# A change to a kernel

A Trainium2 kernel in raw Bass. Each change is traced through the code before it is run; then its result is given, and at the end why.

## The inputs

From the reference program:

~~~python
kernel_name = 'mk_seq_preln_d4_jaxref_r8_87b3b8'
~~~

The reference program's inputs, by name, type and shape:

~~~text
L0_attn_x: float32 [1, 2048, 128]
L0_attn_Wq: float32 [128, 128]
L0_attn_bq: float32 [128]
L0_attn_Wk: float32 [128, 128]
L0_attn_bk: float32 [128]
L0_attn_Wv: float32 [128, 128]
L0_attn_bv: float32 [128]
L0_attn_Wo: float32 [128, 128]
L0_attn_bo: float32 [128]
L0_ffn_W1: float32 [512, 128]
L0_ffn_W2: float32 [128, 512]
L0_ffn_ln_g: float32 [128]
L0_ffn_ln_b: float32 [128]
L0_ffn_router_W: float32 [64, 128]
L0_ffn_router_b: float32 [64]
L0_ffn_raw_U: float32 [64, 128]
L0_ffn_raw_V: float32 [64, 128]
L0_ffn_gamma: float32 [1, 1, 128]
L1_attn_Wq: float32 [128, 128]
L1_attn_bq: float32 [128]
L1_attn_Wk: float32 [128, 128]
L1_attn_bk: float32 [128]
L1_attn_Wv: float32 [128, 128]
L1_attn_bv: float32 [128]
L1_attn_Wo: float32 [128, 128]
L1_attn_bo: float32 [128]
L1_ffn_w1: float32 [128, 512]
L1_ffn_b1: float32 [512]
L1_ffn_w2: float32 [512, 128]
L1_ffn_b2: float32 [128]
L2_attn_Wq: float32 [128, 1024]
L2_attn_Wk: float32 [128, 256]
L2_attn_Wv: float32 [128, 256]
L2_attn_Wo: float32 [1024, 128]
L2_ffn_gate_w: float32 [128, 8]
L2_ffn_w1: float32 [8, 128, 512]
L2_ffn_b1: float32 [8, 512]
L2_ffn_w2: float32 [8, 512, 128]
L2_ffn_b2: float32 [8, 128]
L2_ffn_gamma: float32 [128]
L2_ffn_beta: float32 [128]
L3_attn_w_att_val: float32 [16, 8, 8]
L3_attn_wv_w: float32 [128, 128]
L3_attn_wv_b: float32 [128]
L3_attn_out_w: float32 [128, 128]
L3_attn_out_b: float32 [128]
L3_ffn_norm_scale: float32 [128]
L3_ffn_gate_w: float32 [128, 8]
L3_ffn_gate_b: float32 [8]
L3_ffn_mlp1_w: float32 [8, 128, 512]
L3_ffn_mlp1_b: float32 [8, 512]
L3_ffn_mlp2_w: float32 [8, 256, 128]
L3_ffn_mlp2_b: float32 [8, 128]
~~~

## The kernel

This version passes the check below. Parts that the changes do not touch are left out, as marked.

~~~python
from contextlib import ExitStack
import numpy as np
import concourse.bass as bass
from concourse import mybir
ALU = mybir.AluOpType
ACT = mybir.ActivationFunctionType
AX = mybir.AxisListType
F32 = mybir.dt.float32
F16 = mybir.dt.float16
P = 128
S = 2048
H = 16
CW = 512
CH = S // CW
TT = S // P
# ... lines 16 to 285 left out
def narrow_attention(nc, psum, name, xn, x, ident16, q_all, k_all, v_ext, q_dram, k_dram, wv, wo, bo, bv,
                     inv_dram):
    G = H // 4
    UNITS = G * CH
    STEPS = UNITS * TT
    LEAD = 4
    OFF = TT + LEAD
    PV_LAG = 2
    SLOTS = 3
# ... lines 295 to 299 left out
    with ExitStack() as ctx:
# ... lines 301 to 309 left out
        probs = sb("probs", [P, SLOTS * 4, CW])
# ... lines 311 to 341 left out
        for s in range(STEPS + 1):
            p = s + OFF
            if s < STEPS:
# ... lines 345 to 347 left out
            if s < STEPS and s > G * TT and s % (G * TT) in Y_STEPS:
# ... lines 349 to 412 left out
        def _(pe):
# ... lines 414 to 439 left out
            def pv(s, half):
                g, c, kt = unit_of(s)
                if half == 0:
                    pe.wait_ge(ring_taken, entry["score", s, J_ORDER[3]] + 1)
                    if kt == 0:
                        after(pe, o_copied, s // TT)
                at = slice(half * CW // 2, (half + 1) * CW // 2)
                for j in range(4):
                    mm = nc.tensor.matmul(psum[32 * j:32 * j + 32, O_BANK, at], v_ext[:, kt, 4 * g + j, :],
                                          probs[:, 4 * (s % SLOTS) + j, at], start=kt == 0 and half == 0,
                                          stop=kt == TT - 1 and half == 1)
                if half == 1:
                    mm.then_inc(pv_done, 1)
# ... lines 453 to 466 left out
            for p in range(STEPS + OFF + PV_LAG):
# ... lines 468 to 472 left out
                if p < STEPS:
# ... lines 474 to 478 left out
                if 0 <= s < STEPS:
# ... lines 480 to 483 left out
                if s >= PV_LAG:
                    pv(s - PV_LAG, 0)
                if p < STEPS:
                    max_pair(p, 2)
                if 0 <= s < STEPS:
                    score(s, 0)
                    score(s, 1)
                if s >= PV_LAG:
                    pv(s - PV_LAG, 1)
                if p % TT == 1 and 1 <= p // TT <= UNITS:
                    turn(p // TT - 1)
                if G * TT < s < STEPS and s % (G * TT) in Y_STEPS:
# ... lines 496 to 499 left out
        def _(act):
# ... lines 501 to 513 left out
            def copy_out(u):
                g, c, kt = unit_of(u * TT)
                act.wait_ge(pv_done, (u + 1) * TT)
                nc.scalar.copy(o_sb[:, c % 2, g, :], psum[:, O_BANK, :]).then_inc(o_copied, 1)
# ... lines 518 to 523 left out
            for s in range(STEPS + PV_LAG):
                if s < STEPS:
                    for j in J_ORDER:
                        act.wait_ge(ring_ready, entry["score", s, j] + 1)
                        if j == J_ORDER[0]:
                            after(act, pv_done, s - SLOTS + 1)
                        nc.scalar.activation(probs[:, 4 * (s % SLOTS) + j, :], psum[:, bank(("score", s, j)), :],
# ... lines 531 to 534 left out
                if G * TT < s < STEPS and s % (G * TT) in Y_STEPS:
                    add_bias(s // (G * TT) - 1, Y_STEPS.index(s % (G * TT)))
                if s >= PV_LAG and (s - PV_LAG) % TT == TT - 1:
                    copy_out((s - PV_LAG) // TT)
# ... lines 539 to 541 left out
        def _(dve):
# ... lines 543 to 564 left out
            for p in range(STEPS):
# ... lines 566 to 646 left out
                    sp.dma_start(part[other, g, :], part[own, g, :]).then_inc(twin_in, 16)
            sp.wait_ge(twin_in, 16 * 4 * KJ)
        @block.tensor
        def _(pe):
            pe.wait_ge(w_in, 16 * len(loads))
            pe.wait_ge(squares_ready, 1)
            for first in range(0, J, 4):
                last = min(first + 4, J)
                mm = nc.tensor.matmul(psum[:, first // 4, 0:(last - first) * P], mean_w[:, :],
                                      squares[:, first:last, :], start=True, stop=True)
            mm.then_inc(norms_ready, 1)
            pe.wait_ge(weights_ready, 4)
            for t, (n, c) in enumerate(tiles):
                after(pe, turned_done, t - 1)
                x_c = xn[:, c * CW:(c + 1) * CW]
                nc.tensor.matmul(psum[:, t % 2, :], w[:, n, :], x_c, start=True, stop=True)
                nc.tensor.matmul(psum[:, 2 + t % 2, :], w_turned[:, n, :], x_c, start=True,
                                 stop=True).then_inc(proj_ready, 1)
        @block.scalar
        def _(act):
            act.wait_ge(w_in, 16 * len(loads))
            nc.scalar.activation(squares[:, :, :], w[:, :, :], ACT.Square).then_inc(squares_ready, 1)
            act.wait_ge(step, 2)
            nc.scalar.activation(bound[:, :], bound[:, :], ACT.Sqrt, scale=2.0 * P * P).then_inc(root_ready, 1)
            for t in range(len(tiles)):
                act.wait_ge(value_ready, t + 1)
                for rows, dst in places(t, q_hi, k_hi):
                    nc.scalar.copy(dst, value[rows, t % R, :]).then_inc(high_ready, 1)
        @block.vector
        def _(dve):
            done = [0]
            def link(ins):
                done[0] += 1
                ins.then_inc(step, 1)
                dve.wait_ge(step, done[0])
            dve.wait_ge(norms_ready, 1)
            nc.vector.reduce_max(bound[:, 0:1], psum[:, 0:2, :], AX.XY).then_inc(step, 1)
            nc.vector.reduce_max(bound[:, 1:2], psum[:, 2, 0:KJ * P], AX.X).then_inc(step, 1)
            done[0] = 2
            dve.wait_ge(root_ready, 1)
            link(nc.vector.tensor_scalar(inverse[:, :], bound[:, :], 1e-15, None, ALU.max))
            link(nc.vector.reciprocal(power[:, :], inverse[:, :]))
            link(nc.vector.tensor_scalar(unit[:, :].bitcast(mybir.dt.uint32), power[:, :].bitcast(mybir.dt.uint32),
                                         0x7F800000, None, ALU.bitwise_and))
            link(nc.vector.tensor_scalar(factor[:, :], unit[:, :], QK_BOUND, None, ALU.mult))
            link(nc.vector.tensor_tensor(both[:, :], factor[:, 0:1], factor[:, 1:2], ALU.mult))
            link(nc.vector.reciprocal(exp_scale[:, :], both[:, :]))
            link(nc.vector.tensor_scalar(exp_scale[:, :], exp_scale[:, :], 0.125, None, ALU.mult))
            for t in (w, w_turned):
                for k, at in ((0, slice(0, QJ)), (1, slice(QJ, J))):
                    nc.vector.tensor_scalar(t[:, at, :], t[:, at, :], factor[:, k:k + 1], None,
                                            ALU.mult).then_inc(weights_ready, 1)
            dve.wait_ge(tables_in, 32)
            def turn(t):
                at = slice(tiles[t][1] * CW, (tiles[t][1] + 1) * CW)
                dve.wait_ge(proj_ready, t + 1)
                after(dve, value_ready, t - R + 1)
                nc.vector.tensor_tensor(by_cos[:, t % R, :], psum[:, t % 2, :], cos[:, at], ALU.mult)
                nc.vector.tensor_tensor(by_sin[:, t % R, :], psum[:, 2 + t % 2, :], sin[:, at],
                                        ALU.mult).then_inc(turned_done, 1)
            def low(t):
                for k, ((rows, high), (rows, dst)) in enumerate(zip(places(t, q_hi, k_hi), places(t, q_lo, k_lo))):
                    dve.wait_ge(high_ready, parts_through(t) + k + 1)
                    nc.vector.tensor_tensor(dst, value[rows, t % R, :], high, ALU.subtract).then_inc(low_ready, 1)
            for t in range(len(tiles)):
                turn(t)
                if t >= LOW_LAG:
                    low(t - LOW_LAG)
            for t in range(len(tiles) - LOW_LAG, len(tiles)):
                low(t)
        @block.gpsimd
        def _(pool):
            for t in range(len(tiles)):
                pool.wait_ge(turned_done, t + 1)
                after(pool, low_ready, parts_through(t - R + 1))
                nc.gpsimd.tensor_tensor(value[:, t % R, :], by_cos[:, t % R, :], by_sin[:, t % R, :],
                                        ALU.add).then_inc(value_ready, 1)
def wide_attention(nc, psum, name, xn, x, ident16, q_hi, q_lo, k_hi, k_lo, exp_scale, wv, wo, inv_dram):
    G = H // 4
    UNITS = G * CH
# ... lines 727 to 739 stand in the diff
        sem = stage_semaphores(nc, ctx, name)
        w_v = sb("w_v", [P, 2 * P])
        w_o = sb("w_o", [P, 2 * G, P])
        v_all = sb("v_all", [P, TT, 2 * P])
        probs = sb("probs", [P, SLOTS * 4, CW])
        row_unit = sb("row_unit", [P, P], F16)
        ones = sb("ones", [P, 32])
        tile_max = sb("tile_max", [P, 2, 4, 4, CH])
        neg_max = sb("neg_max", [P, 16])
        max_parts = sb("max_parts", [P, 32], F16)
        max_rows = sb("max_rows", [32, 2, P], F16)
        m_rows = sb("m_rows", [P, 2, CW], F16)
        sums = sb("sums", [P, 4, CW])
        sum_sb = sb("sum_sb", [P, CW])
        sums_t = sb("sums_t", [P, 16])
        inverse = sb("inverse", [P, 16])
        inverse_all = sb("inverse_all", [P, 2, CW])
        o_sb = sb("o_sb", [P, 2, CW])
        y_sb = sb("y_sb", [P, CW])
        w_in = sem("w_in")
        consts_set = sem("consts_set")
        ring_ready = sem("ring_ready")
        ring_taken = sem("ring_taken")
        max_ready = sem("max_ready")
        max_taken = sem("max_taken")
        neg_step = sem("neg_step")
        parts_ready = sem("parts_ready")
        rows_in = sem("rows_in")
        pv_done = sem("pv_done")
        dve_added = sem("dve_added")
        pool_added = sem("pool_added")
        o_copied = sem("o_copied")
        sums_in = sem("sums_in")
        inverse_ready = sem("inverse_ready")
        inverse_out = sem("inverse_out")
        inverse_in = sem("inverse_in")
        scaled = sem("scaled")
        x_ready = sem("x_ready")
        order = [("v", t, 0) for t in range(TT)] + [("turn", 0, 0)]
        for s in range(STEPS):
            p = s + OFF
            order += [("score", s, j) for j in J_ORDER]
            if p % TT == 1 and 2 <= p // TT <= UNITS:
                order.append(("turn", p // TT - 1, 0))
            if s % TT == SUM_STEP and s > TT:
                order.append(("sum", s // TT - 1, 0))
            if s % TT == Y_STEP and s > TT:
                order.append(("y", s // TT - 1, 0))
        order += [("sum", UNITS - 1, 0), ("y", UNITS - 1, 0)]
        entry = {key: n for n, key in enumerate(order)}
        def bank(key):
            return S_BANK + entry[key] % S_BANKS
        def unit_of(s):
            u = s // TT
            return u % G, u // G, s % TT
        def adds_through(s):
            return 2 * (s // TT * (TT - 1) + s % TT) if s >= 0 else 0
        block = ctx.enter_context(nc.Block())
        @block.sync
        def _(sp):
            sp.dma_start(w_v[:, :], wv).then_inc(w_in, 16)
            sp.dma_start(w_o[:, :, :], wo).then_inc(w_in, 16)
            def put_rows(u):
                sp.wait_ge(ring_taken, entry["turn", u, 0] + 1)
                for part in range(2):
                    sp.dma_start(m_rows[part:P:32, u % 2, :],
                                 max_rows[part * 16:part * 16 + 16, u % 2, :]).then_inc(rows_in, 16)
            def put_sums(u):
                sp.wait_ge(ring_taken, entry["sum", u, 0] + 1)
                after(sp, inverse_ready, u)
                sp.dma_start(sums_t[:, :], sum_sb[0:P:32, :]).then_inc(sums_in, 16)
            def put_inverse(u):
                sp.wait_ge(inverse_ready, u + 1)
                sp.dma_start(inv_dram[u].rearrange("j (a t) -> (j a) t", t=16), inverse[:, :]).then_inc(inverse_out, 16)
                sp.wait_ge(inverse_out, 16 * (u + 1))
                after(sp, scaled, 2 * u)
                for j in range(4):
                    sp.dma_start(inverse_all[64 * (j % 2):64 * (j % 2) + 64, j // 2, :],
                                 inv_dram[u, j, :].partition_broadcast(64)).then_inc(inverse_in, 16)
            put_rows(0)
# ... lines 820 to 825 left out
        def _(pe):
            PRODUCTS = ((q_hi, k_hi), (q_lo, k_hi), (q_hi, k_lo))
            def max_pair(p, j0):
                g, c, i = unit_of(p)
                qt, kc = i // CH, i % CH
                for t in (0, 1):
                    after(pe, max_taken, 4 * p + j0 + t - M_BANKS + 1)
                for k, (q, key) in enumerate(PRODUCTS):
                    for t in (0, 1):
                        j = J_ORDER[j0 + t]
                        rows = slice(64 * (j % 2), 64 * (j % 2) + 64)
                        mm = nc.tensor.matmul(psum[:, (4 * p + j0 + t) % M_BANKS, :],
                                              q[rows, 2 * g + j // 2, c * CW + qt * P:c * CW + qt * P + P],
                                              key[rows, g, kc * CW:kc * CW + CW], start=k == 0, stop=k == 2)
                        if k == 2:
                            mm.then_inc(max_ready, 1)
            def claim(key):
                after(pe, ring_taken, entry[key] - S_BANKS + 1)
            def score_pair(s, j0):
                g, c, kt = unit_of(s)
                for j in J_ORDER[j0:j0 + 2]:
                    claim(("score", s, j))
                for k, (q, key) in enumerate(PRODUCTS):
                    for j in J_ORDER[j0:j0 + 2]:
                        rows = slice(64 * (j % 2), 64 * (j % 2) + 64)
                        nc.tensor.matmul(psum[:, bank(("score", s, j)), :], key[rows, g, kt * P:kt * P + P],
                                         q[rows, 2 * g + j // 2, c * CW:c * CW + CW], start=k == 0, stop=False)
                for j in J_ORDER[j0:j0 + 2]:
                    rows = slice(32 * j, 32 * j + 2)
                    nc.tensor.matmul(psum[:, bank(("score", s, j)), :], row_unit[rows, :], m_rows[rows, s // TT % 2, :],
                                     start=False, stop=True).then_inc(ring_ready, 1)
            def turn(u):
                pe.wait_ge(parts_ready, u + 1)
                claim(("turn", u, 0))
                nc.tensor.transpose(psum[0:32, bank(("turn", u, 0)), 0:P // 2].bitcast(F16), max_parts[:, :],
                                    ident16[:, :]).then_inc(ring_ready, 1)
            def pv(s):
                g, c, kt = unit_of(s)
                pe.wait_ge(ring_taken, entry["score", s, J_ORDER[3]] + 1)
                if kt == 0:
                    after(pe, o_copied, 2 * (s // TT))
                for j in range(4):
                    at = 64 * (j % 2)
                    mm = nc.tensor.matmul(psum[at:at + 64, O_BANK + j // 2, :], v_all[:, kt, 64 * g:64 * g + 64],
                                          probs[:, 4 * (s % SLOTS) + j, :], start=kt == 0, stop=kt == TT - 1)
                mm.then_inc(pv_done, 1)
            def sum_up(u):
                pe.wait_ge(dve_added, adds_through(u * TT + TT - 1))
                pe.wait_ge(pool_added, adds_through(u * TT + TT - 1))
                claim(("sum", u, 0))
                for j in range(4):
                    mm = nc.tensor.matmul(psum[32 * j:32 * j + 32, bank(("sum", u, 0)), :], ones[:, :], sums[:, j, :],
                                          start=True, stop=True)
                mm.then_inc(ring_ready, 1)
            def y(u):
                g = u % G
                pe.wait_ge(scaled, 2 * (u + 1))
                claim(("y", u, 0))
                for b in range(2):
                    mm = nc.tensor.matmul(psum[:, bank(("y", u, 0)), :], w_o[:, 2 * g + b, :], o_sb[:, b, :],
                                          start=b == 0, stop=b == 1)
                mm.then_inc(ring_ready, 1)
            pe.wait_ge(consts_set, 2)
            for p in range(STEPS + OFF + PV_LAG):
                s = p - OFF
                if p < STEPS:
                    max_pair(p, 0)
                if p < TT:
                    if p == 0:
                        pe.wait_ge(w_in, 32)
                    claim(("v", p, 0))
                    nc.tensor.matmul(psum[:, bank(("v", p, 0)), 0:2 * P], xn[:, p * P:(p + 1) * P], w_v[:, :],
                                     start=True, stop=True).then_inc(ring_ready, 1)
                if 0 <= s < STEPS:
                    if s % TT == 0:
                        pe.wait_ge(rows_in, 32 * (s // TT + 1))
                    score_pair(s, 0)
                if p < STEPS:
                    max_pair(p, 2)
                if 0 <= s < STEPS:
# ... lines 906 to 913 stand in the diff
                    y(s // TT - 1)
            sum_up(UNITS - 1)
            y(UNITS - 1)
        @block.scalar
        def _(act):
            def copy_rows(u):
                act.wait_ge(ring_ready, entry["turn", u, 0] + 1)
                after(act, rows_in, 32 * (u - 1))
                nc.scalar.copy(max_rows[:, u % 2, :],
                               psum[0:32, bank(("turn", u, 0)), 0:P // 2].bitcast(F16)).then_inc(ring_taken, 1)
            def copy_sums(u):
                act.wait_ge(ring_ready, entry["sum", u, 0] + 1)
                after(act, sums_in, 16 * u)
                nc.scalar.copy(sum_sb[:, :], psum[:, bank(("sum", u, 0)), :]).then_inc(ring_taken, 1)
            def copy_y(u):
                act.wait_ge(ring_ready, entry["y", u, 0] + 1)
                after(act, x_ready, u)
                nc.scalar.copy(y_sb[:, :], psum[:, bank(("y", u, 0)), :]).then_inc(ring_taken, 1)
            def copy_out(u):
                act.wait_ge(pv_done, (u + 1) * TT)
                for b in range(2):
                    nc.scalar.copy(o_sb[:, b, :], psum[:, O_BANK + b, :]).then_inc(o_copied, 1)
            for t in range(TT):
                act.wait_ge(ring_ready, entry["v", t, 0] + 1)
                nc.scalar.copy(v_all[:, t, :], psum[:, bank(("v", t, 0)), 0:2 * P]).then_inc(ring_taken, 1)
            copy_rows(0)
            for s in range(STEPS + PV_LAG):
                if s < STEPS:
                    for j in J_ORDER:
                        act.wait_ge(ring_ready, entry["score", s, j] + 1)
                        if j == J_ORDER[0] and s >= SLOTS:
                            old = s - SLOTS
                            act.wait_ge(pv_done, old + 1)
                            last = old + 1 if old % TT == 0 else old
                            act.wait_ge(dve_added, adds_through(last))
                            act.wait_ge(pool_added, adds_through(last))
                        nc.scalar.activation(probs[:, 4 * (s % SLOTS) + j, :], psum[:, bank(("score", s, j)), :],
                                             ACT.Exp, scale=exp_scale).then_inc(ring_taken, 1)
                p = s + OFF
                if p % TT == 1 and 2 <= p // TT <= UNITS:
                    copy_rows(p // TT - 1)
                if TT < s < STEPS and s % TT == SUM_STEP:
# ... lines 956 to 963 stand in the diff
            u, kt = s // TT, s % TT
            if kt == 0:
                return
            if kt == 1 and u:
                eng.wait_ge(ring_ready, entry["sum", u - 1, 0] + 1)
            eng.wait_ge(ring_taken, entry["score", s, j] + 1)
            if kt > 1:
                eng.wait_ge(added, adds_through(s - 1) - 1 + j % 2)
            before = probs[:, 4 * ((s - 1) % SLOTS) + j, :] if kt == 1 else sums[:, j, :]
            engine.tensor_tensor(sums[:, j, :], before, probs[:, 4 * (s % SLOTS) + j, :], ALU.add).then_inc(added, 1)
        @block.vector
        def _(dve):
            def take_max(p, t):
                i = p % TT
                j, n = J_ORDER[t], 4 * p + t
                dve.wait_ge(max_ready, n + 1)
                nc.vector.tensor_reduce(tile_max[:, (p // TT) % 2, j, i // CH, i % CH:i % CH + 1],
                                        psum[:, n % M_BANKS, :], AX.X, ALU.max).then_inc(max_taken, 1)
            def split_max(u):
                dve.wait_ge(max_taken, 4 * TT * (u + 1))
                nc.vector.tensor_reduce(neg_max[:, :], tile_max[:, u % 2, :, :, :].rearrange("p j q c -> p (j q) c"),
                                        AX.X, ALU.max, negate=True).then_inc(neg_step, 1)
                dve.wait_ge(neg_step, 2 * u + 1)
                if u:
                    dve.wait_ge(ring_ready, entry["turn", u - 1, 0] + 1)
                nc.vector.tensor_scalar(max_parts[:, 0:16], neg_max[:, :], 1.0 / MAX_UNIT, None,
                                        ALU.mult).then_inc(neg_step, 1)
                dve.wait_ge(neg_step, 2 * u + 2)
                nc.vector.scalar_tensor_tensor(max_parts[:, 16:32], neg_max[:, :], 1.0 / MAX_UNIT,
                                               max_parts[:, 0:16], ALU.mult, ALU.subtract).then_inc(parts_ready, 1)
            def invert(u):
                dve.wait_ge(sums_in, 16 * (u + 1))
                after(dve, inverse_out, 16 * u)
                nc.vector.reciprocal(inverse[:, :], sums_t[:, :]).then_inc(inverse_ready, 1)
            for p in range(STEPS + OFF + 1):
                s = p - OFF
                if p < STEPS:
                    for t in range(4):
                        take_max(p, t)
                    if p % TT == TT - 1:
                        split_max(p // TT)
                if 1 <= s <= STEPS:
                    for j in (0, 1):
                        add_up(dve, nc.vector, s - 1, j, dve_added)
                if TT < s < STEPS and s % TT == INVERT_STEP:
                    invert(s // TT - 1)
            invert(UNITS - 1)
        @block.gpsimd
        def _(pool):
            def scale_out(u):
                pool.wait_ge(inverse_in, 64 * (u + 1))
                pool.wait_ge(o_copied, 2 * (u + 1))
                for b in range(2):
                    nc.gpsimd.tensor_tensor(o_sb[:, b, :], o_sb[:, b, :], inverse_all[:, b, :],
                                            ALU.mult).then_inc(scaled, 1)
            def add_y(u):
                pool.wait_ge(ring_taken, entry["y", u, 0] + 1)
                at = slice(u // G * CW, (u // G + 1) * CW)
                after(pool, x_ready, u)
                nc.gpsimd.tensor_tensor(x[:, at], x[:, at], y_sb[:, :], ALU.add).then_inc(x_ready, 1)
            nc.gpsimd.memset(row_unit[:, :], MAX_UNIT).then_inc(consts_set, 1)
            nc.gpsimd.memset(ones[:, :], 1.0).then_inc(consts_set, 1)
            for s in range(STEPS):
                for j in (2, 3):
                    add_up(pool, nc.gpsimd, s, j, pool_added)
                if s > TT and s % TT == SCALE_STEP:
                    scale_out(s // TT - 1)
                if s > TT and s % TT == Y_STEP + 1:
                    add_y(s // TT - 1)
            scale_out(UNITS - 1)
            add_y(UNITS - 1)
def mlp(nc, psum, name, xn, w1_dram, b1_dram, w2_dram, b2_dram, x):
    HB = 4
    with ExitStack() as ctx:
        def sb(n, shape, dt=F32):
            return ctx.enter_context(nc.sbuf_tensor(f"{name}_{n}", shape, dt))
        sem = stage_semaphores(nc, ctx, name)
        w1 = sb("w1", [P, HB * P])
        w2 = sb("w2", [P, HB, P])
        b1 = sb("b1", [P, HB])
# ... lines 1044 to 1667 left out
~~~

## The check

Each version is built for the chip and then run in the instruction-level simulator with its race detector on. The run must end, and the outputs must be finite and agree with the reference within bounds. A version can fail by a data race, a semaphore race, a deadlock, NaN or inf, wrong values, a read of memory that it has not written, or a refusal by the build. The simulator fills memory that was never written with NaN and refuses most reads of bytes that still belong to an earlier tile.

## Change 1, to the kernel above

~~~diff
--- before.py
+++ after.py
@@ -727,13 +727,13 @@
     STEPS = UNITS * TT
     LEAD = 3
     OFF = TT + LEAD
-    PV_LAG = 2
-    SLOTS = 3
+    PV_LAG = 3
+    SLOTS = 4
     M_BANKS = 3
     S_BANK, S_BANKS = 3, 3
     O_BANK = 6
     J_ORDER = (0, 1, 3, 2)
-    SUM_STEP, INVERT_STEP, SCALE_STEP, Y_STEP = 2, 5, 7, 9
+    SUM_STEP, INVERT_STEP, SCALE_STEP, Y_STEP = 2, 6, 8, 10
     with ExitStack() as ctx:
         def sb(n, shape, dt=F32):
             return ctx.enter_context(nc.sbuf_tensor(f"{name}_{n}", shape, dt))
@@ -906,8 +906,9 @@
                     score_pair(s, 2)
                 if p % TT == 1 and 1 <= p // TT <= UNITS:
                     turn(p // TT - 1)
-                if s >= PV_LAG:
+                if s >= PV_LAG and s % 2 == 1:
                     pv(s - PV_LAG)
+                    pv(s - PV_LAG + 1)
                 if TT < s < STEPS and s % TT == SUM_STEP:
                     sum_up(s // TT - 1)
                 if TT < s < STEPS and s % TT == Y_STEP:
@@ -956,8 +957,8 @@
                     copy_sums(s // TT - 1)
                 if TT < s < STEPS and s % TT == Y_STEP:
                     copy_y(s // TT - 1)
-                if s >= PV_LAG and (s - PV_LAG) % TT == TT - 1:
-                    copy_out((s - PV_LAG) // TT)
+                if s >= TT and s % TT == 1:
+                    copy_out(s // TT - 1)
             copy_sums(UNITS - 1)
             copy_y(UNITS - 1)
         def add_up(eng, engine, s, j, added):
~~~

### Trace

1. Hunks in order.
 - Constants of `wide_attention`: `PV_LAG` 2→3 and `SLOTS` 3→4, which touch the size of `probs`, its slot indices and the loop ends. `INVERT_STEP, SCALE_STEP, Y_STEP` go 5, 7, 9→6, 8, 10, which touch `order`, `entry`, the ring banks 3–5 and the waits on `inverse_ready`, `scaled` and `x_ready`.
 - PE loop: `pv` runs in pairs on odd `s` (banks 6 and 7, `pv_done`).
 - ACT loop: new condition for `copy_out` (banks 6 and 7, `o_sb`, `o_copied`).

2. Sizes. `TT` = 16, `G` = 4, `CH` = 4, so `UNITS` = 16, `STEPS` = 256, `OFF` = 19. `probs` becomes 16·512·4 = 32 KiB per partition, up from 24 KiB. The other tensors of this function are `v_all` 16, `sums` 8, `w_o` 4, `inverse_all` 4, `o_sb` 4, then 2 each for `m_rows`, `sum_sb`, `y_sb`, `w_v` 1, and about 1.6 KiB of small ones, so about 77 KiB in all. The declarations of `q_hi`, `q_lo`, `k_hi`, `k_lo`, `x` and `xn` are left out. If the first four are 2-byte (shapes 8·2048 and 4·2048 per partition) they take 96 KiB, and `x`, `xn` in F32 take 16, giving about 189 KiB. The Trainium skill gives about 208 KiB usable. The exact total cannot be formed, but nothing printed shows an overflow.

3. Does the pairing cover every `pv` exactly once? The PE loop runs p to 277, so s to 258. s = 3 issues pv 0 and 1; s = 5 issues 2 and 3; s = 17 issues 14 and 15; s = 19 issues 16 and 17; s = 257 issues 254 and 255; s = 258 is even and issues nothing. All 256 appear, in order. `pv_done` therefore reaches n+1 after pv n, as before.

4. Can a slot of `probs` be overwritten too early? exp(s) writes slot s%4 and waits for `pv_done` ≥ s−3, i.e. pv(s−4), and for both add counters through s−4, or through s−3 when (s−4)%16 == 0. The latter covers the kt = 1 add, which reads `probs[:, 4 * ((s - 1) % SLOTS) + j, :]`, the kt = 0 slot. For s = 20: old = 16, last = 17, `adds_through(17)` = 2·(15+1) = 32, the count after the kt = 1 adds. The waits scale with `SLOTS`, so writer and readers are ordered.

5. Can ACT wait for a `pv` that PE issues only after needing that ACT step? exp(s) needs pv(s−4). For even s this is issued at PE step s−1, for odd s at s−2. Neither follows scores of step s. exp(4) needs pv 0, issued at s = 3, and pv 0 and 1 need only exp 0 and 1. `score_pair(4, 2)` claims a bank freed by exp 4, and that already has pv 0 ahead of it. No cycle here.

6. Do the adds close a cycle? exp(20) needs the kt = 1 adds of step 17. DVE issues its own (j = 0, 1) at its iteration s = 18, after `take_max` for p = 37, Pool issues the others (j = 2, 3) at its iteration 17, and they wait for `ring_ready` of sum 0. PE issues `sum_up(0)` at s = 18, after `pv` (none at an even s). `sum_up` needs adds through step 15, done at DVE iteration 16 and at Pool iteration 15, and a bank whose earlier entry is an exp of step 18. exp(18) needs pv 14, issued at s = 17, and adds of step 14. All of that lies before step 20. DVE's step 17 maxima need only PE step 17's max pairs. This chain ends.

7. Accumulator banks 6 and 7. Is the last partial sum read in time, and not overwritten? `copy_out(u)` now fires at s = 17, 33, …, 257 with u = 0…15; the ACT loop ends at 258, so all 16 occur. `act.wait_ge(pv_done, (u + 1) * TT)` at s = 17 needs 16, reached by pv 15 at PE step 17. That pv needs exp 15, earlier on ACT, and PE reaches it after scores 17, whose claims need exps of step 17 that precede `copy_out` on ACT. The next writer, pv 16 at PE step 19, waits `o_copied` ≥ 2. ACT has passed step 17 by then without needing step 19. No PSUM access of one bank is left unordered.

8. `o_sb` with the later Y step. `copy_out(1)` at s = 33 overwrites what `y(0)` reads at PE step 26. The wait `pv_done` ≥ 32 is met only by pv 31, issued at PE step 33, after `y(0)` on the same engine; the Trainium skill states that matmuls start and complete in program order. `scale_out(0)` precedes `y(0)` through `scaled`. Closed with seven steps of margin.

9. The shifted chain for unit 0: sum at PE 18, `copy_sums` at ACT 18, `put_sums`, `invert(0)` at DVE 22, `put_inverse`, `scale_out(0)` at Pool 24, `y(0)` at PE 26, `copy_y` at ACT 26, `add_y(0)` at Pool 27. Could Pool stalled at 24 block what it waits for? Ahead of `invert(0)`, which waits for `sums_in`, DVE iteration 22 has its adds of step 21 and the maxima of PE step 22 only. exp(28) needs Pool adds of step 24, made before the stall; exp(29) needs those of 25, which follow `scaled`. PE stops in `y(0)` at 26 until Pool passes 24, and Pool 24 needs exp 24, which needs pv 20, issued at step 23. The body of SP's unit loop (lines 820 to 825) is left out and unchanged; sums, inverse and the next rows still become available in the same order (steps 2, 6 and 14).

10. Does `order` still match issue and release? `order` uses the same `Y_STEP` and places y after the scores of that step. PE issues scores, turn (s%16 == 14), pv, sum, y. ACT releases exps, rows, sums, y, so `ring_ready` and `ring_taken` count in entry order. `pv` and `copy_out` use neither counter as producer.

11. Tail. After s = 258, PE's `sum_up(15)` needs the adds of step 255, made at DVE iteration 256 (the loop reaches 256) and Pool's last trip. ACT has done `copy_out(15)` at 257. `copy_sums(15)`, `invert(15)`, `scale_out(15)`, `y(15)` and `copy_y(15)` follow outside the loops without a cycle. The accumulation order over kt and the `start`/`stop` flags are unchanged, so the numbers should be too.

12. Weighing. The riskiest new access is exp(s) writing a fourth slot while paired `pv` runs later; it is closed by `act.wait_ge(pv_done, old + 1)` and the two add waits. The new `copy_out` step is closed by the waits on `pv_done` and `o_copied`. The one doubt left is the space total with 8 KiB more, which the printed lines do not show to be exceeded. The forecast is a pass.

Verdict before the run: it passes the check (chance of passing: 88 in 100).

### Result

The version passed the check. It also gave the right result on a Trainium2 chip.

## Why change 1 passed

A near version deadlocked:

~~~text
DeadlockException: Deadlock detected!
simulate(): machine quiescent with 24 timeline(s) still parked — deadlock:
  Core 0: ACT waits for PE, PE waits for ACT.
  The program has branches, so an instruction said to be still to come may never run.
  Core 0: ACT is stuck at I-33514 (TensorCopy, kernel.py:930): att2_ring_ready (Sem104) is 94 and must be >= 95. PE I-23615 (Matmult, kernel.py:877) would add 1, but comes 8 instructions after I-23605, where PE is stuck; 993 more instructions would add to it.
  Core 0: PE is stuck at I-23605 (Matmult, kernel.py:869): att2_o_copied (Sem114) is 0 and must be >= 2. ACT I-33516 (TensorCopy, kernel.py:938) would add 1, but comes 1 i
~~~

From that version to this one:

~~~diff
--- before.py
+++ after.py
@@ -728,5 +728,5 @@
     LEAD = 3
     OFF = TT + LEAD
-    PV_LAG = 2
+    PV_LAG = 3
     SLOTS = 4
     M_BANKS = 3
@@ -734,5 +734,5 @@
     O_BANK = 6
     J_ORDER = (0, 1, 3, 2)
-    SUM_STEP, INVERT_STEP, SCALE_STEP, Y_STEP = 2, 5, 7, 9
+    SUM_STEP, INVERT_STEP, SCALE_STEP, Y_STEP = 2, 6, 8, 10
     with ExitStack() as ctx:
         def sb(n, shape, dt=F32):
@@ -907,13 +907,11 @@
                 if p % TT == 1 and 1 <= p // TT <= UNITS:
                     turn(p // TT - 1)
-                if s >= PV_LAG and s % 2 == 0:
-                    if s > PV_LAG:
-                        pv(s - PV_LAG - 1)
+                if s >= PV_LAG and s % 2 == 1:
                     pv(s - PV_LAG)
+                    pv(s - PV_LAG + 1)
                 if TT < s < STEPS and s % TT == SUM_STEP:
                     sum_up(s // TT - 1)
                 if TT < s < STEPS and s % TT == Y_STEP:
                     y(s // TT - 1)
-            pv(STEPS - 1)
             sum_up(UNITS - 1)
             y(UNITS - 1)
@@ -941,5 +939,5 @@
                 nc.scalar.copy(v_all[:, t, :], psum[:, bank(("v", t, 0)), 0:2 * P]).then_inc(ring_taken, 1)
             copy_rows(0)
-            for s in range(STEPS + PV_LAG + 1):
+            for s in range(STEPS + PV_LAG):
                 if s < STEPS:
                     for j in J_ORDER:
@@ -960,5 +958,5 @@
                 if TT < s < STEPS and s % TT == Y_STEP:
                     copy_y(s // TT - 1)
-                if s > PV_LAG and s % TT == PV_LAG:
+                if s >= TT and s % TT == 1:
                     copy_out(s // TT - 1)
             copy_sums(UNITS - 1)
~~~

The delicate place is the change of unit, where PE's `pv(16)` must wait for ACT to empty banks 6 and 7, while ACT also waits for PE's `sum_up(0)`.

In the near version `PV_LAG` was 2 and PE at s = 18 issued `pv(15)`, then `pv(16)`, then `sum_up(0)`. ACT at s = 18 ran `copy_sums(0)` before `copy_out(0)`. `pv(16)` has kt = 0, so `after(pe, o_copied, 2 * (s // TT))` needs 2; `copy_sums(0)` needs `entry["sum", 0, 0] + 1`. That entry is 16 + 1 + 19·4 + 1 = 94, so 95 is needed. The message reports exactly this pair: ACT at 94 of 95 on `att2_ring_ready`, PE at 0 of 2 on `att2_o_copied`.

This version breaks the cycle on both queues. `if s >= PV_LAG and s % 2 == 1:` with lag 3 issues `pv(14)` and `pv(15)` at s = 17, and `pv(16)` at s = 19, after `sum_up(0)` at 18. `if s >= TT and s % TT == 1:` puts `copy_out(0)` at ACT step 17, before `copy_sums(0)` at 18. Its wait for 16 on `pv_done` is met by `pv(15)`. Every later unit repeats the pattern.

The deciding rule comes from the code: each engine's waits block its later instructions, and the message shows the resulting cycle.

The trace in hindsight. The forecast was right. 

Steps 6 and 7 decided it together: `sum_up(0)` at s = 18 comes "after `pv` (none at an even s)", and `copy_out(0)` at ACT step 17 precedes `pv 16` at PE step 19. The trace never set `copy_sums(0)` against `copy_out(0)` on ACT, the pair on which the near version hung, and step 12 named the `probs` slot as the riskiest access.

Step 6 left a gap: the maxima ahead of the kt = 1 adds are p = 37, issued at PE step 18, not the step 17 ones it closes with.

Step 2 rested on guessed 2-byte types for left-out tensors, and step 9 on the left-out SP loop; the pass settles both for this build and run.

To carry over. When paired or delayed work shifts across a unit boundary, list each engine's order in that one step and check that no wait for a drained accumulator bank sits ahead of the instruction that the draining engine awaits first.
